# A change to a kernel

A Trainium2 kernel in Tile. Each change is traced through the code before it is run; then its result is given, and at the end why.

## The inputs

From the reference program:

~~~python
kernel_name = 'mk_xattn_seq_d1_seqx_r4_28c815'
~~~

The reference program's inputs, by name, type and shape:

~~~text
x: float32 [128, 128, 256]
ctx_1024: float32 [128, 128, 256]
L0_xattn_Wq: float32 [256, 256]
L0_xattn_bq: float32 [256]
L0_xattn_Wk: float32 [256, 256]
L0_xattn_bk: float32 [256]
L0_xattn_Wv: float32 [256, 256]
L0_xattn_bv: float32 [256]
L0_xattn_Wo: float32 [256, 256]
L0_xattn_bo: float32 [256]
L0_xattn_ln1_g: float32 [256]
L0_xattn_ln1_b: float32 [256]
L0_xattn_W1: float32 [256, 1024]
L0_xattn_b1: float32 [1024]
L0_xattn_W2: float32 [1024, 256]
L0_xattn_b2: float32 [256]
L0_xattn_ln2_g: float32 [256]
L0_xattn_ln2_b: float32 [256]
~~~

## The kernel

This version passes the check below.

~~~python
from contextlib import ExitStack
import concourse.bass as bass
import concourse.tile as tile
from concourse import mybir
from concourse.masks import make_identity
from concourse._compat import with_exitstack
F32 = mybir.dt.float32
AF = mybir.ActivationFunctionType
ALU = mybir.AluOpType
AX = mybir.AxisListType
P = 128
NEG_INF = -1e30
LN_EPS = 1e-5
@with_exitstack
def tile_cross_attention_block(
    ctx: ExitStack,
    tc: tile.TileContext,
    x: bass.AP,
    c: bass.AP,
    Wq: bass.AP,
    Wk: bass.AP,
    Wv: bass.AP,
    Wo: bass.AP,
    W1: bass.AP,
    W2: bass.AP,
    bq: bass.AP,
    bk: bass.AP,
    b1: bass.AP,
    bv: bass.AP,
    bo: bass.AP,
    b2: bass.AP,
    ln1_g: bass.AP,
    ln1_b: bass.AP,
    ln2_g: bass.AP,
    ln2_b: bass.AP,
    out: bass.AP,
):
    nc = tc.nc
    B, S, D = x.shape
    assert S == P
    DFF = W1.shape[1]
    H = 16
    DK = D // H
    KC = D // P
    FC = DFF // P
    TP = 2 * P
    NS = P // 32
    HH = H // 2
    NP = B // 2
    HP = P // 2
    QSCALE = 1.0 / DK ** 0.5
    ET = mybir.EngineType
    ctx.enter_context(
        tc.manual_schedule(engines={ET.PE, ET.DVE, ET.Activation, ET.Pool, ET.SP})
    )
    const = ctx.enter_context(tc.tile_pool(name="const", bufs=1))
    loads = ctx.enter_context(tc.tile_pool(name="loads", bufs=3))
    proj = ctx.enter_context(tc.tile_pool(name="proj", bufs=2))
    soft = ctx.enter_context(tc.tile_pool(name="soft", bufs=1))
    ffn = ctx.enter_context(tc.tile_pool(name="ffn", bufs=2))
    small = ctx.enter_context(tc.tile_pool(name="small", bufs=2))
    dram = ctx.enter_context(
        tc.tile_pool(name="dram", bufs=2, space=bass.MemoryType.DRAM)
    )
    psum = ctx.enter_context(tc.tile_pool(name="psum", bufs=1, space=bass.MemoryType.PSUM))
    states = {}
    blocks_of, tokens_of = {}, {}
    def load(ps, both="xc"):
        n = len(ps)
        for which in both:
            src = x if which == "x" else c
            t = loads.tile(
                [P, KC, n * 2 * NS, 32], F32, tag=f"{which}b{n}", name=f"{which}b_{ps[0]}",
                bufs=n,
            )
            blocks = src[2 * ps[0] : 2 * ps[0] + 2 * n].rearrange(
                "b (i t) (k j f) -> j t k (b i) f", t=32, k=KC, f=32
            )
            for j in range(NS):
                nc.sync.dma_start(t[32 * j : 32 * j + 32], blocks[j])
            for u, p in enumerate(ps):
                blocks_of[which, p] = t[:, :, u * 2 * NS : (u + 1) * 2 * NS]
    def load_tokens(g, us=slice(0, 4)):
        if g not in tokens_of:
            tokens_of[g] = loads.tile([P, 4, D], F32, tag="x", name=f"x_{g}", bufs=2)
        nc.sync.dma_start(
            tokens_of[g][:, us], x[4 * g + us.start : 4 * g + us.stop].rearrange("b p d -> p b d")
        )
    def weight(w, name):
        n = w.shape[0] // P
        t = const.tile([P, n, w.shape[1]], F32, tag=name, name=name)
        nc.sync.dma_start(t, w.rearrange("(k p) n -> p k n", p=P))
        return t
    def column(v, name):
        t = const.tile([P, v.shape[1]], F32, tag=name, name=name)
        nc.scalar.dma_start(t, v)
        return t
    def chunks(v, name):
        t = const.tile([P, KC], F32, tag=name, name=name)
        nc.scalar.dma_start(t, v.rearrange("o (k p) -> p (o k)", p=P))
        return t
    def row(v, name):
        t = const.tile([P, v.shape[1]], F32, tag=name, name=name)
        nc.sync.dma_start(t, v.to_broadcast([P, v.shape[1]]))
        return t
    load_tokens(0, slice(0, 2))
    wk = weight(Wk, "wk")
    wq = weight(Wq, "wq")
    c_first = const.tile([P, 4, D], F32, tag="c_first", name="c_first")
    nc.scalar.dma_start(c_first[:, 0:2], c[0:2].rearrange("b p d -> p b d"))
    bk_c = column(bk, "bk_c")
    bq_c = column(bq, "bq_c")
    wv = weight(Wv, "wv")
    load_tokens(0, slice(2, 4))
    nc.sync.dma_start(c_first[:, 2:4], c[2:4].rearrange("b p d -> p b d"))
    power = const.tile([P, 2, 1], F32, tag="power", name="power")
    nc.gpsimd.memset(power, -0.5)
    ident = const.tile([P, P], F32, tag="ident", name="ident")
    make_identity(nc, ident)
    table = const.tile([P, 2, 1], F32, tag="table", name="table")
    nc.scalar.activation(table, power, AF.Exp)
    wo = weight(Wo, "wo")
    bo_r = row(bo, "bo_r")
    bv_c = chunks(bv, "bv_c")
    b1_c = column(b1, "b1_c")
    g1_c = chunks(ln1_g, "g1_c")
    be1_c = chunks(ln1_b, "be1_c")
    load([2, 3])
    w1 = weight(W1, "w1")
    g1_r = row(ln1_g, "g1_r")
    be1_r = row(ln1_b, "be1_r")
    b2_r = row(b2, "b2_r")
    w2 = weight(W2, "w2")
    load_tokens(1)
    load([4, 5])
    g2_r = row(ln2_g, "g2_r")
    be2_r = row(ln2_b, "be2_r")
    be1b_r = const.tile([P, D], F32, tag="be1b_r", name="be1b_r")
    neg = const.tile([P, 2, HP], F32, tag="neg", name="neg")
    nc.gpsimd.memset(neg, 0.0)
    for part in (slice(0, HP), slice(HP, P)):
        nc.gpsimd.affine_select(
            out=neg[part, 1, :], in_=neg[part, 1, :], compare_op=ALU.is_gt, fill=NEG_INF,
            base=0, pattern=[[-1, HP]], channel_multiplier=1,
        )
    one = const.tile([1, P], F32, tag="one", name="one")
    nc.gpsimd.memset(one, 1.0)
    half4 = const.tile([P, 2, NS], F32, tag="half4", name="half4")
    half = const.tile([P, 2], F32, tag="half", name="half")
    nc.gpsimd.memset(half4, 1.0)
    for e in range(2):
        nc.gpsimd.affine_select(
            out=half4[:, e, :], in_=half4[:, e, :], compare_op=ALU.is_ge, fill=0.0,
            base=-DK * e, pattern=[[-32, NS]], channel_multiplier=1,
        )
        nc.gpsimd.affine_select(
            out=half4[:, e, :], in_=half4[:, e, :], compare_op=ALU.is_ge, fill=0.0,
            base=DK * e + DK - 1, pattern=[[32, NS]], channel_multiplier=-1,
        )
    nc.vector.tensor_reduce(half, half4, AX.X, ALU.add)
    vzs, vds = [], []
    for i in range(2):
        vz = const.tile([P, 2, HH, 4, DK], F32, tag=f"vz{i}", name=f"vz{i}")
        nc.gpsimd.memset(vz, 0.0)
        vzs.append(vz)
        vd = const.tile([P, 2, HH, 2, DK], F32, tag=f"vd{i}", name=f"vd{i}")
        nc.gpsimd.memset(vd, 0.0)
        vds.append(vd)
    cxT = const.tile([P, KC, 2, P], F32, tag="cxT", name="cxT")
    nc.gpsimd.memset(cxT, 0.0)
    bov_r = const.tile([P, D], F32, tag="bov_r", name="bov_r")
    turns = [0]
    def at_bank(i, name):
        return psum.tile([P, 512], F32, tag=f"b{i}", name=name)
    def bank(name):
        turns[0] += 1
        return at_bank(4 + turns[0] % 4, name)
    def transposed(src, name):
        pt = bank(name)
        for k in range(KC):
            for s in range(2):
                at = (2 * k + s) * P
                nc.tensor.transpose(
                    pt[:, at : at + P], src[:, s, k * P : (k + 1) * P], ident
                )
        return pt
    def across(dst, src, name, queue):
        n = src.shape[2]
        mid = dram.tile([NS, NS, 32, n], F32, tag=name[: name.index("_")], name=name)
        for i in range(NS):
            queue.dma_start(
                mid[i].rearrange("j b n -> b j n"), src[32 * i : 32 * i + 32]
            )
        queue.dma_start(dst, mid.rearrange("i j b n -> (j b) i n"))
    def tokens(p, which):
        st = states.setdefault(p, {})
        st[which + "T"] = proj.tile([P, KC, TP], F32, tag=which + "T", name=f"{which}T_{p}")
        nc.vector.transpose(
            st[which + "T"], blocks_of.pop((which, p)).rearrange("p k u f -> p k (u f)")
        )
    def add_bo(p):
        st = states[p]
        st["xb"] = proj.tile([P, 2, D], F32, tag="xb", name=f"xb_{p}")
        nc.gpsimd.tensor_tensor(
            st["xb"], tokens_of[p // 2][:, p % 2 * 2 : p % 2 * 2 + 2], bov_r[:, None, :].to_broadcast([P, 2, D]), ALU.add
        )
    def project(w, src, ps):
        for m in range(KC):
            for k in range(KC):
                nc.tensor.matmul(
                    ps[:, m * TP : (m + 1) * TP], w[:, k, m * P : (m + 1) * P], src[:, k, :],
                    start=(k == 0), stop=(k == KC - 1),
                )
        return ps
    def queries(p):
        st = states[p]
        st["qT"] = proj.tile([P, KC, TP], F32, tag="qT", name=f"qT_{p}")
        pq = project(wq, st["xT"], at_bank(4, f"pq_{p}") if p > 3 else bank(f"pq_{p}"))
        for m in range(KC):
            nc.scalar.activation(
                st["qT"][:, m, :], pq[:, m * TP : (m + 1) * TP], AF.Identity,
                bias=bqs_c[:, m : m + 1], scale=QSCALE,
            )
    def keys(p):
        st = states[p]
        st["kT"] = proj.tile([P, KC, 2, TP], F32, tag="kT", name=f"kT_{p}")
        pk = project(wk, st["cT"], at_bank(0, f"pk_{p}") if p > 3 else bank(f"pk_{p}"))
        for m in range(KC):
            for e in range(2):
                nc.scalar.activation(
                    st["kT"][:, m, e, :], pk[:, m * TP : (m + 1) * TP], AF.Identity,
                    bias=bkh[:, m, e : e + 1], scale=half[:, e : e + 1],
                )
    def values(p):
        st = states[p]
        pv = st["pv"] = at_bank(1, f"pv_{p}") if p > 3 else bank(f"pv_{p}")
        for s in range(2):
            for k in range(KC):
                nc.tensor.matmul(
                    pv[:, s * D : (s + 1) * D], st["cT"][:, k, s * P : (s + 1) * P], wv[:, k, :],
                    start=(k == 0), stop=(k == KC - 1),
                )
    def values_out(p):
        st = states[p]
        pv = st.pop("pv")
        st["vz"], st["vd"] = vzs[p % 2], vds[p % 2]
        for s in range(2):
            nc.scalar.copy(
                st["vz"][:, s, :, 0:4:3, :],
                pv[:, s * D : (s + 1) * D].rearrange("p (r e d) -> p r e d", e=2, d=DK),
            )
        for e in range(2):
            nc.scalar.copy(
                st["vd"][e * HP : (e + 1) * HP, :, :, e, :].rearrange("p s r d -> p (s r) d"),
                pv[:HP].rearrange("p (u e d) -> p u e d", e=2, d=DK)[:, :, e, :],
            )
    def wide(name):
        return soft.tile([P, NS * (H + HH) * 32], F32, tag="wide", name=name, bufs=4)
    def room(p, hi):
        st = states[p]
        if "sm" not in st:
            st["sm"] = wide(f"sm_{p}")
        at = H * P if not hi else 0
        n = P if hi else HP
        st["sm", hi] = st["sm"][:, at : at + H * n].rearrange("p (h j) -> p h j", j=n)
        st["nmx", hi] = small.tile([P, H], F32, tag=f"nmx{hi}", name=f"nmx{hi}_{p}")
    def scores(p, hi):
        st = states[p]
        n = P if hi else HP
        sps = [at_bank(r, f"pss{hi}_{p}_{r}") for r in range(NS)]
        for m in range(KC):
            for s in range(2):
                first = s * P
                for r in range(NS):
                    strip = slice(32 * r, 32 * r + 32)
                    nc.tensor.matmul(
                        sps[r][
                            s * HP : (s + 1) * HP, m * 2 * n : (m + 1) * 2 * n
                        ].rearrange("p (e j) -> p e j", e=2),
                        st["qT"][strip, m, first + hi * HP : first + hi * HP + HP],
                        st["kT"][strip, m, :, first : first + n],
                        start=True, stop=True,
                    )
        st["sps", hi] = sps
        room(p, hi)
    def scores_both(p):
        st = states[p]
        for hi in range(2):
            st["sps", hi] = [
                at_bank(r if hi else (6, 7, 4, 5)[r], f"pss{hi}_{p}_{r}") for r in range(NS)
            ]
            room(p, hi)
        one, two = (0, 1), (2, 3)
        for strips, hi, m in (
            (two, 0, 0), (one, 1, 0), (two, 0, 1), (one, 1, 1),
            (two, 1, 0), (two, 1, 1), (one, 0, 0), (one, 0, 1),
        ):
            n = P if hi else HP
            for s in range(2):
                for r in strips:
                    strip, first = slice(32 * r, 32 * r + 32), s * P
                    nc.tensor.matmul(
                        st["sps", hi][r][
                            s * HP : (s + 1) * HP, m * 2 * n : (m + 1) * 2 * n
                        ].rearrange("p (e j) -> p e j", e=2),
                        st["qT"][strip, m, first + hi * HP : first + hi * HP + HP],
                        st["kT"][strip, m, :, first : first + n],
                        start=True, stop=True,
                    )
    def mask(p, hi, rs):
        st = states[p]
        n = P if hi else HP
        no = neg.rearrange("p u j -> p (u j)") if hi else neg[:, 1, :]
        for r in rs:
            nc.vector.tensor_tensor(
                st["sm", hi][:, 4 * r : 4 * r + 4, :],
                st["sps", hi][r][:, : 4 * n].rearrange("p (n j) -> p n j", j=n),
                no[:, None, :].to_broadcast([P, 4, n]),
                ALU.add,
            )
    def maximum(p, hi, part):
        st = states[p]
        n = P if hi else HP
        sm, nmx = st["sm", hi], st["nmx", hi]
        nc.vector.tensor_reduce(nmx[:, part], sm[:, part, :], AX.X, ALU.max, negate=True)
        nc.gpsimd.tensor_tensor(
            sm[:, part, :], sm[:, part, :],
            nmx[:, part, None].to_broadcast([P, part.stop - part.start, n]), ALU.add,
        )
    def exponential(p, hi, part):
        sm = states[p]["sm", hi]
        nc.scalar.activation(sm[:, part, :], sm[:, part, :], AF.Exp)
    ALL, ONE, TWO = slice(0, H), slice(0, HH), slice(HH, H)
    def sums(p, hi, part):
        st = states[p]
        sm = st["sm", hi]
        n = sm.shape[2]
        su = small.tile([P, H], F32, tag=f"su{hi}", name=f"su{hi}_{p}_{part.start}")
        rs = small.tile([P, H], F32, tag=f"rs{hi}", name=f"rs{hi}_{p}_{part.start}")
        su, rs = su[:, part], rs[:, part]
        nc.vector.tensor_reduce(su, sm[:, part, :], AX.X, ALU.add)
        nc.vector.reciprocal(rs, su)
        nc.gpsimd.tensor_tensor(
            sm[:, part, :], sm[:, part, :],
            rs[:, :, None].to_broadcast([P, part.stop - part.start, n]), ALU.mult,
        )
    def turn(p, hi, t):
        st = states[p]
        if "tb" not in st:
            st["tb"] = wide(f"tb_{p}").rearrange("p (j n) -> p j n", j=NS)
        at = (t if hi else 2) * 256
        nc.vector.transpose(
            st["tb"][:, :, at : at + 256].rearrange("p j (n a) -> p n j a", a=32),
            st["sm", hi].rearrange("p h j -> p (h j)")[:, t * 1024 : (t + 1) * 1024].rearrange(
                "p (n j a) -> p n j a", j=NS, a=32
            ),
        )
    def bring(p, queue, which):
        st = states[p]
        if "pT" not in st:
            pT = st["pT whole"] = wide(f"pT_{p}").rearrange("p (i n) -> p i n", i=NS)
            st["pT"] = pT.rearrange("p i (n a) -> p i n a", a=32)
        for u in which:
            i, j = u // NS, u % NS
            queue.dma_start(
                st["pT whole"][32 * j : 32 * j + 32, i, :], st["tb"][32 * i : 32 * i + 32, j, :]
            )
    def turn_on_pe(p, hi, ts):
        st = states[p]
        sm = st["sm", hi].rearrange("p h j -> p (h j)")
        if "pT" not in st:
            pT = wide(f"pT_{p}").rearrange("p (i n) -> p i n", i=NS)
            st["pT"] = pT.rearrange("p i (n a) -> p i n a", a=32)
        for t in ts:
            pt = bank(f"ptp{hi}_{p}_{t}")
            for i in range(4):
                at = (4 * t + i) * P
                nc.tensor.transpose(pt[:, i * P : (i + 1) * P], sm[:, at : at + P], ident)
            n = 4 * t if hi else H + 4 * t
            nc.scalar.copy(
                st["pT"][:, :, n : n + 4, :].rearrange("p i n a -> p n i a"),
                pt.rearrange("p (n i a) -> p n i a", i=NS, a=32),
            )
    def weigh(p):
        st = states[p]
        pT = st.pop("pT")
        pc = at_bank(7, f"pc_{p}") if p > 1 else bank(f"pc_{p}")
        for m in range(KC):
            for s in range(2):
                at = (m * 2 + s) * P
                for j in range(NS):
                    nc.tensor.matmul(
                        pc[32 * j : 32 * j + 32, at : at + HP],
                        st["vd"][:, s, 4 * m + j].rearrange("p e d -> p (e d)"),
                        pT[:, 2 * s : 2 * s + 2, H + 2 * j + m, :],
                        start=True, stop=True,
                    )
            for s in range(2):
                at = (m * 2 + s) * P
                for e in range(2):
                    for j in range(NS):
                        nc.tensor.matmul(
                            pc[32 * j : 32 * j + 32, at + HP : at + P],
                            st["vz"][:, s, 4 * m + j, 2 * e : 2 * e + 2, :].rearrange(
                                "p e d -> p (e d)"
                            ),
                            pT[:, 2 * s : 2 * s + 2, 4 * j + 2 * m + e, :],
                            start=(e == 0), stop=(e == 1),
                        )
        st["pc"] = pc
    def context(p):
        pc = states[p].pop("pc").rearrange("p (u i) -> p u i", i=P)
        nc.scalar.copy(cxT.rearrange("p m s i -> p (m s) i")[:, :, 1:], pc[:, :, 1:])
    def attention_out(p):
        st = states[p]
        po = st["po"] = at_bank(5, f"po_{p}") if p > 1 else bank(f"po_{p}")
        for s in range(2):
            for k in range(KC):
                nc.tensor.matmul(
                    po[:, s * D : (s + 1) * D], cxT[:, k, s, :], wo[:, k, :],
                    start=(k == 0), stop=(k == KC - 1),
                )
    def stats(p, t, i):
        st = states[p]
        mv = st["mv", i] = small.tile([P, 2, 2], F32, tag=f"mv{i}", name=f"mv{i}_{p}")
        for s in range(2):
            bs = small.tile([P, 6], F32, tag="bs", name=f"bs{i}_{p}_{s}", bufs=4)
            nc.vector.bn_stats(bs, t[:, s])
            nc.vector.bn_aggr(mv[:, s], bs)
    def deviation(p, i):
        st = states[p]
        ve = small.tile([P, 2, 1], F32, tag=f"ve{i}", name=f"ve{i}_{p}")
        sd = st["sd", i] = small.tile([P, 2, 1], F32, tag=f"sd{i}", name=f"sd{i}_{p}")
        nc.gpsimd.tensor_scalar(ve, st["mv", i][:, :, 1:2], LN_EPS, None, ALU.add)
        nc.gpsimd.tensor_tensor(sd, ve, power, ALU.pow)
    def attention_sum(p):
        st = states[p]
        t1 = st["t1"] = ffn.tile([P, 2, D], F32, tag="t1", name=f"t1_{p}")
        nc.vector.tensor_tensor(
            t1, st.pop("po").rearrange("p (s d) -> p s d", s=2), st.pop("xb"), ALU.add
        )
    def attention_stats(p):
        stats(p, states[p]["t1"], 1)
        deviation(p, 1)
    def norm1(p):
        st = states[p]
        x1 = st["x1"] = ffn.tile([P, 2, D], F32, tag="x1", name=f"x1_{p}")
        t1, mv, sd = st.pop("t1"), st.pop(("mv", 1)), st.pop(("sd", 1))
        for s in range(2):
            if p != 1:
                nc.scalar.activation(
                    x1[:, s], t1[:, s], AF.Identity, bias=st["nb", 1][:, s], scale=sd[:, s]
                )
                continue
            nc.vector.tensor_scalar(
                x1[:, s], t1[:, s], mv[:, s, 0:1], sd[:, s], ALU.subtract, ALU.mult
            )
    def residual1(p):
        st = states[p]
        x1b = st["x1b"] = ffn.tile([P, 2, D], F32, tag="x1b", name=f"x1b_{p}", bufs=3)
        nc.gpsimd.tensor_tensor(
            x1b, st["x1"], g1_r[:, None, :].to_broadcast([P, 2, D]), ALU.mult
        )
        nc.gpsimd.tensor_tensor(
            x1b, x1b, be1b_r[:, None, :].to_broadcast([P, 2, D]), ALU.add
        )
    def shift(p, i):
        st = states[p]
        nb = st["nb", i] = small.tile([P, 2, 1], F32, tag=f"nb{i}", name=f"nb{i}_{p}")
        for s in range(2):
            nc.gpsimd.tensor_scalar(
                nb[:, s], st["mv", i][:, s, 0:1], st["sd", i][:, s], -1.0, ALU.mult, ALU.mult
            )
    def scale_and_shift(p):
        st = states[p]
        deviation(p, 2)
        shift(p, 2)
    def norm2(p):
        st = states[p]
        t2, sd, nb = st["t2"], st["sd", 2], st["nb", 2]
        for s in range(2):
            nc.scalar.activation(
                t2[:, s], t2[:, s], AF.Identity, bias=nb[:, s], scale=sd[:, s]
            )
    def finish(p):
        t2 = states[p]["t2"]
        nc.gpsimd.tensor_tensor(t2, t2, g2_r[:, None, :].to_broadcast([P, 2, D]), ALU.mult)
        nc.gpsimd.tensor_tensor(t2, t2, be2_r[:, None, :].to_broadcast([P, 2, D]), ALU.add)
    def norm_alone(t2, mean, sd):
        nc.vector.scalar_tensor_tensor(t2, t2, mean, g2_r, ALU.subtract, ALU.mult)
        nc.vector.scalar_tensor_tensor(t2, t2, sd, be2_r, ALU.mult, ALU.add)
    def store(p):
        nc.sync.dma_start(
            out[2 * p : 2 * p + 2].rearrange("b p d -> p b d"), states.pop(p)["t2"]
        )
    b1e_c = const.tile([P, FC], F32, tag="b1e_c", name="b1e_c")
    b1s = const.tile([P, DFF // NS], F32, tag="b1s", name="b1s")
    def fold_norm1():
        ps = bank("ps_b1")
        n = DFF // NS
        for k in range(KC):
            for j in range(NS):
                nc.tensor.matmul(
                    ps[32 * j : 32 * j + 1, :n].rearrange("o (p u) -> o p u", p=P),
                    be1_c[:, k : k + 1],
                    w1[:, k, j * n : (j + 1) * n].rearrange("d (u p) -> d p u", p=P),
                    start=(k == 0), stop=(k == KC - 1),
                )
        for j in range(NS):
            at = slice(32 * j, 32 * j + 1)
            nc.scalar.copy(b1s[at], ps[at, :n])
    def add_b1():
        for j in range(NS):
            nc.sync.dma_start(
                b1e_c[:, 2 * j : 2 * j + 2],
                b1s[32 * j : 32 * j + 1].rearrange("o (p u) -> o p u", p=P),
            )
    def scale_w1():
        for k in range(KC):
            nc.scalar.activation(
                w1[:, k, :], w1[:, k, :], AF.Identity, bias=0.0, scale=g1_c[:, k : k + 1]
            )
    def fold_values():
        ps = bank("ps_bv")
        for k in range(KC):
            nc.tensor.matmul(
                ps[:, :D], bvw[:, k, :], wo[:, k, :], start=(k == 0), stop=False
            )
        nc.tensor.matmul(ps[:, :D], one, bo_r[0:1], start=False, stop=True)
        return ps
    def add_values(ps):
        nc.scalar.copy(bov_r, ps[:, :D])
    def turn_x1(p, queue=nc.sync):
        st = states[p]
        tb = ffn.tile([P, NS, 4 * 32], F32, tag="tbx", name=f"tbx_{p}")
        nc.vector.transpose(
            tb.rearrange("p j (u a) -> p u j a", a=32),
            st["x1"].rearrange("p s (k j a) -> p (s k) j a", k=KC, a=32),
        )
        x1T = ffn.tile([P, NS, 4 * 32], F32, tag="x1T", name=f"x1T_{p}")
        across(x1T, tb, f"x1t_{p}", queue)
        st["x1T"] = x1T.rearrange("p i (s k a) -> p s i k a", s=2, k=KC)
    def turn_x1_on_pe(p):
        st = states[p]
        x1T = ffn.tile([P, NS, 4 * 32], F32, tag="x1T", name=f"x1T_{p}")
        st["x1T"] = x1T.rearrange("p i (s k a) -> p s i k a", s=2, k=KC)
        pt = transposed(st["x1"], f"ptn_{p}").rearrange(
            "p (k s i a) -> p k s i a", k=KC, s=2, i=NS
        )
        for k in range(KC):
            if p == 0:
                nc.scalar.activation(
                    st["x1T"][:, :, :, k, :], pt[:, k], AF.Identity,
                    bias=be1_c[:, k : k + 1], scale=g1_c[:, k : k + 1],
                )
            else:
                nc.scalar.copy(st["x1T"][:, :, :, k, :], pt[:, k])
    def hidden(p, fs, between=None):
        st = states[p]
        if fs[0] == 0:
            st["hT"] = ffn.tile([P, FC, TP], F32, tag="hT", name=f"hT_{p}", bufs=1)
        for f in fs[::2]:
            if p == 0:
                ph = bank(f"ph_{p}_{f}")
            else:
                ph = at_bank((2, 3, 4, 0)[f // 2], f"ph_{p}_{f}")
            for i in range(2):
                for k in range(KC):
                    nc.tensor.matmul(
                        ph[:, i * TP : (i + 1) * TP].rearrange("p (s i a) -> p s i a", s=2, a=32),
                        w1[:, k, (f + i) * P : (f + i + 1) * P], st["x1T"][:, :, :, k, :],
                        start=(k == 0), stop=(k == KC - 1),
                    )
            for i in range(2):
                nc.scalar.activation(
                    st["hT"][:, f + i, :], ph[:, i * TP : (i + 1) * TP], AF.Relu,
                    bias=(b1e_c if p else b1_c)[:, f + i : f + i + 1], scale=1.0,
                )
            if between:
                between(f)
    def second(p, s, fs=range(FC), pad=0):
        st = states[p]
        if s == 0 and fs[0] == 0:
            st["py"] = at_bank(6, f"py_{p}")
        for f in fs:
            nc.tensor.matmul(
                st["py"][:, s * D : (s + 1) * D], st["hT"][:, f, s * P : (s + 1) * P],
                w2[:, f, :], start=(f == 0), stop=(f == FC - 1),
            )
            for _ in range(pad):
                nc.tensor.nop(hint="pad", nofuse=True)
    def second_sum(p):
        st = states[p]
        t2 = st["t2"] = ffn.tile([P, 2, D], F32, tag="t2", name=f"t2_{p}")
        nc.vector.tensor_tensor(
            t2, st.pop("py").rearrange("p (s d) -> p s d", s=2), st.pop("x1b"), ALU.add
        )
    warm = bank("warm")
    for i in range(12):
        nc.tensor.transpose(warm[:, i % 4 * P : (i % 4 + 1) * P], ident, ident)
    states[0] = {}
    for which, first in (("c", c_first[:, 0:2]), ("x", tokens_of[0][:, 0:2])):
        st = states[0]
        st[which + "T"] = proj.tile([P, KC, TP], F32, tag=which + "T", name=f"{which}T_0")
        pt = transposed(first, f"pt{which}_0")
        nc.vector.tensor_copy(st[which + "T"].rearrange("p k i -> p (k i)"), pt)
    bkh = const.tile([P, KC, 2], F32, tag="bkh", name="bkh")
    for m in range(KC):
        nc.vector.tensor_scalar(bkh[:, m, :], half, bk_c[:, m : m + 1], None, ALU.mult)
    bqs_c = const.tile([P, KC], F32, tag="bqs_c", name="bqs_c")
    nc.vector.tensor_scalar(bqs_c, bq_c, QSCALE, None, ALU.mult)
    bvw = const.tile([P, KC, P], F32, tag="bvw", name="bvw")
    nc.vector.memset(bvw[:, :, 0:1], 0.0)
    nc.vector.tensor_copy(bvw[:, :, 1:], bv_c[:, :, None].to_broadcast([P, KC, P - 1]))
    st["kT"] = proj.tile([P, KC, 2, TP], F32, tag="kT", name="kT_0")
    for m in range(KC):
        pk = bank(f"pk_0_{m}")
        for k in range(KC):
            nc.tensor.matmul(
                pk[:, :TP], wk[:, k, m * P : (m + 1) * P], st["cT"][:, k, :],
                start=(k == 0), stop=(k == KC - 1),
            )
        for e in range(2):
            if m == 0:
                nc.scalar.activation(
                    st["kT"][:, m, e, :], pk[:, :TP], AF.Identity,
                    bias=bkh[:, m, e : e + 1], scale=half[:, e : e + 1],
                )
            else:
                nc.vector.tensor_scalar(
                    st["kT"][:, m, e, :], pk[:, :TP], half[:, e : e + 1],
                    bkh[:, m, e : e + 1], ALU.mult, ALU.add,
                )
    st["qT"] = proj.tile([P, KC, TP], F32, tag="qT", name="qT_0")
    for m in range(KC):
        pq = bank(f"pq_0_{m}")
        for k in range(KC):
            nc.tensor.matmul(
                pq[:, :TP], wq[:, k, m * P : (m + 1) * P], st["xT"][:, k, :],
                start=(k == 0), stop=(k == KC - 1),
            )
        if m == 0:
            nc.scalar.activation(
                st["qT"][:, m, :], pq[:, :TP], AF.Identity,
                bias=bqs_c[:, m : m + 1], scale=QSCALE,
            )
        else:
            nc.vector.tensor_scalar(
                st["qT"][:, m, :], pq[:, :TP], QSCALE, bqs_c[:, m : m + 1],
                ALU.mult, ALU.add,
            )
    A, B = (0, 1), (2, 3)
    scores(0, 1)
    states[1] = {}
    for which, first in (("x", tokens_of[0][:, 2:4]), ("c", c_first[:, 2:4])):
        st = states[1]
        st[which + "T"] = proj.tile([P, KC, TP], F32, tag=which + "T", name=f"{which}T_1")
        pt = transposed(first, f"pt{which}_1")
        nc.scalar.copy(st[which + "T"].rearrange("p k i -> p (k i)"), pt)
    values(0)
    values_out(0)
    mask(0, 1, A)
    maximum(0, 1, ONE)
    mask(0, 1, B)
    maximum(0, 1, TWO)
    exponential(0, 1, ONE)
    queries(1)
    scores(0, 0)
    mask(0, 0, A)
    mask(0, 0, B)
    maximum(0, 0, ALL)
    exponential(0, 1, TWO)
    sums(0, 1, ONE)
    keys(1)
    sums(0, 1, TWO)
    exponential(0, 0, ALL)
    values(1)
    ps_bv = fold_values()
    sums(0, 0, ALL)
    scores(1, 1)
    mask(1, 1, A)
    maximum(1, 1, ONE)
    turn_on_pe(0, 1, range(2))
    add_values(ps_bv)
    values_out(1)
    turn_on_pe(0, 1, range(2, 4))
    mask(1, 1, B)
    maximum(1, 1, TWO)
    add_bo(0)
    turn_on_pe(0, 0, range(2))
    tokens(2, "x")
    scores(1, 0)
    exponential(1, 1, ONE)
    weigh(0)
    context(0)
    mask(1, 0, A)
    mask(1, 0, B)
    maximum(1, 0, ALL)
    tokens(2, "c")
    exponential(1, 1, TWO)
    queries(2)
    attention_out(0)
    sums(1, 1, ONE)
    attention_sum(0)
    attention_stats(0)
    shift(0, 1)
    exponential(1, 0, ALL)
    sums(1, 1, TWO)
    keys(2)
    norm1(0)
    sums(1, 0, ALL)
    nc.gpsimd.tensor_tensor(be1b_r, be1_r, b2_r, ALU.add)
    values(2)
    values_out(2)
    def load_ahead(p):
        if p % 2 == 0 and p + 4 < NP:
            load([p + 4, p + 5], "x")
        if p % 2 == 1:
            if p + 3 < NP:
                load([p + 3, p + 4], "c")
            if 3 < p < NP - 1:
                load_tokens((p + 1) // 2)
    def low_scores(p):
        scores(p, 0)
        mask(p, 0, A)
        mask(p, 0, B)
        maximum(p, 0, ALL)
    EVERY = range(NS * NS)
    def third():
        p = 2
        scores(p, 1)
        mask(p, 1, A)
        maximum(p, 1, ONE)
        turn_x1_on_pe(0)
        turn_on_pe(1, 1, range(2))
        fold_norm1()
        add_b1()
        hidden(0, range(FC // 4))
        mask(p, 1, B)
        maximum(p, 1, TWO)
        exponential(p, 1, ONE)
        low_scores(p)
        hidden(0, range(FC // 4, FC // 2))
        turn_on_pe(1, 1, range(2, 4))
        turn_on_pe(1, 0, range(2))
        hidden(0, range(FC // 2, 3 * FC // 4))
        tokens(3, "x")
        add_bo(1)
        sums(p, 1, ONE)
        exponential(p, 1, TWO)
        tokens(3, "c")
        load_ahead(2)
        load_tokens(2)
        exponential(p, 0, ALL)
        sums(p, 1, TWO)
        weigh(p - 1)
        context(p - 1)
        queries(p + 1)
        sums(p, 0, ALL)
        add_bo(2)
        turn(p, 1, 0)
        turn(p, 1, 1)
        attention_out(p - 1)
        attention_sum(p - 1)
        turn(p, 0, 0)
        bring(p, nc.sync, EVERY[:8])
        attention_stats(p - 1)
        tokens(p + 2, "x")
        tokens(p + 2, "c")
        keys(p + 1)
        norm1(p - 1)
        turn_x1(p - 1)
        values(p + 1)
        values_out(p + 1)
        add_bo(p + 1)
        residual1(0)
        residual1(p - 1)
        hidden(0, range(3 * FC // 4, FC), lambda f: bring(p, nc.scalar, EVERY[8:]))
    LATE_FIRST = (*EVERY[8:], *EVERY[:8])
    def fourth():
        p = 3
        load_ahead(p)
        scores(p, 1)
        mask(p, 1, A)
        maximum(p, 1, ONE)
        second(0, 0)
        mask(p, 1, B)
        maximum(p, 1, TWO)
        exponential(p, 1, ONE)
        second(0, 1)
        tokens(p + 2, "c")
        sums(p, 1, ONE)
        exponential(p, 1, TWO)
        second_sum(0)
        sums(p, 1, TWO)
        weigh(p - 1)
        context(p - 1)
        scores(p, 0)
        scale_w1()
        nc.gpsimd.tensor_tensor(b1e_c, b1e_c, b1_c, ALU.add)
        queries(p + 1)
        mask(p, 0, A)
        mask(p, 0, B)
        maximum(p, 0, ALL)
        exponential(p, 0, ALL)
        turn(p, 1, 0)
        turn(p, 1, 1)
        attention_out(p - 1)
        attention_sum(p - 1)
        attention_stats(p - 1)
        shift(p - 1, 1)
        sums(p, 0, ALL)
        tokens(p + 2, "x")
        keys(p + 1)
        hidden(1, range(FC), lambda f: norm1(p - 1) if f == 2 else None)
        turn_x1(p - 1)
        turn(p, 0, 0)
        bring(p, nc.sync, LATE_FIRST)
        stats(0, states[0]["t2"], 2)
        scale_and_shift(0)
        norm2(0)
    def fifth():
        p = 4
        load_ahead(p)
        scores_both(p)
        mask(p, 0, B)
        mask(p, 1, A)
        maximum(p, 1, ONE)
        queries(p + 1)
        mask(p, 1, B)
        maximum(p, 1, TWO)
        exponential(p, 1, ONE)
        mask(p, 0, A)
        maximum(p, 0, ALL)
        keys(p + 1)
        exponential(p, 1, TWO)
        values(p)
        values_out(p)
        sums(p, 1, ONE)
        exponential(p, 0, ALL)
        sums(p, 1, TWO)
        sums(p, 0, ALL)
        tokens(p + 2, "x")
        tokens(p + 2, "c")
        second(1, 0)
        second(1, 1)
        turn(p, 1, 0)
        turn(p, 1, 1)
        turn(p, 0, 0)
        bring(p, nc.sync, LATE_FIRST)
        hidden(2, range(FC // 2))
    def step(p):
        last = p == NP - 1
        weigh(p - 2)
        context(p - 2)
        scores_both(p)
        second_sum(p - 4)
        residual1(p - 3)
        finish(p - 5)
        store(p - 5)
        add_bo(p - 1)
        load_ahead(p)
        mask(p, 0, B)
        mask(p, 1, A)
        maximum(p, 1, ONE)
        if not last:
            queries(p + 1)
        attention_out(p - 2)
        mask(p, 1, B)
        maximum(p, 1, TWO)
        exponential(p, 1, ONE)
        mask(p, 0, A)
        attention_sum(p - 2)
        attention_stats(p - 2)
        shift(p - 2, 1)
        maximum(p, 0, ALL)
        if not last:
            keys(p + 1)
        exponential(p, 1, TWO)
        values(p)
        stats(p - 4, states[p - 4]["t2"], 2)
        scale_and_shift(p - 4)
        values_out(p)
        sums(p, 1, ONE)
        exponential(p, 0, ALL)
        sums(p, 1, TWO)
        def between(f):
            if f == (FC // 2 if p == 5 else 2):
                norm1(p - 2)
        hidden(p - 3, range(FC // 2 if p == 5 else 0, FC), between)
        turn_x1(p - 2)
        norm2(p - 4)
        sums(p, 0, ALL)
        if p + 2 < NP:
            tokens(p + 2, "x")
            tokens(p + 2, "c")
        turn(p, 1, 0)
        turn(p, 1, 1)
        turn(p, 0, 0)
        bring(p, nc.sync, LATE_FIRST)
        pad = 7 if p in (28, 51) else 0
        second(p - 3, 0, pad=pad)
        second(p - 3, 1, pad=pad)
    third()
    fourth()
    fifth()
    for p in range(5, NP):
        step(p)
    p = NP - 1
    weigh(p - 1)
    context(p - 1)
    second_sum(p - 3)
    residual1(p - 2)
    finish(p - 4)
    add_bo(p)
    hidden(p - 2, range(2))
    attention_out(p - 1)
    attention_sum(p - 1)
    attention_stats(p - 1)
    shift(p - 1, 1)
    stats(p - 3, states[p - 3]["t2"], 2)
    scale_and_shift(p - 3)
    store(p - 4)
    hidden(p - 2, range(2, FC), lambda f: norm1(p - 1) if f == 4 else None)
    turn_x1(p - 1)
    norm2(p - 3)
    second(p - 2, 0)
    second(p - 2, 1)
    weigh(p)
    context(p)
    second_sum(p - 2)
    residual1(p - 1)
    finish(p - 3)
    hidden(p - 1, range(2))
    attention_out(p)
    attention_sum(p)
    attention_stats(p)
    shift(p, 1)
    stats(p - 2, states[p - 2]["t2"], 2)
    scale_and_shift(p - 2)
    store(p - 3)
    hidden(p - 1, range(2, FC), lambda f: norm1(p) if f == 4 else None)
    turn_x1(p)
    norm2(p - 2)
    residual1(p)
    finish(p - 2)
    second(p - 1, 0)
    second(p - 1, 1)
    store(p - 2)
    second_sum(p - 1)
    hidden(p, range(FC))
    stats(p - 1, states[p - 1]["t2"], 2)
    deviation(p - 1, 2)
    for s in range(2):
        norm_alone(states[p - 1]["t2"][:, s], states[p - 1]["mv", 2][:, s, 0:1], states[p - 1]["sd", 2][:, s])
    store(p - 1)
    st = states[NP - 1]
    t2 = ffn.tile([P, 2, D], F32, tag="t2", name="t2_last")
    for s in range(2):
        py = at_bank(6 + s, f"py_last_{s}")
        for f in range(FC):
            nc.tensor.matmul(
                py[:, :D], st["hT"][:, f, s * P : (s + 1) * P], w2[:, f, :],
                start=(f == 0), stop=(f == FC - 1),
            )
        nc.vector.tensor_tensor(t2[:, s], py[:, :D], st["x1b"][:, s], ALU.add)
        bs = small.tile([P, 6], F32, tag="bs", name=f"bs_last_{s}", bufs=4)
        mv = small.tile([P, 2], F32, tag="mvl", name=f"mv_last_{s}")
        nc.vector.bn_stats(bs, t2[:, s])
        nc.vector.bn_aggr(mv, bs)
        sd = small.tile([P, 1], F32, tag="sdl", name=f"sd_last_{s}")
        nc.vector.tensor_scalar(sd, mv[:, 1:2], LN_EPS, None, ALU.add)
        nc.gpsimd.tensor_tensor(sd, sd, power[:, 0], ALU.pow)
        norm_alone(t2[:, s], mv[:, 0:1], sd)
        nc.sync.dma_start(out[2 * NP - 2 + s], t2[:, s])
_PLAIN = ["x", "ctx_1024", "L0_xattn_Wq", "L0_xattn_Wk", "L0_xattn_Wv", "L0_xattn_Wo", "L0_xattn_W1", "L0_xattn_W2"]
_COLUMNS = ["L0_xattn_bq", "L0_xattn_bk", "L0_xattn_b1"]
_ROWS = ["L0_xattn_bv", "L0_xattn_bo", "L0_xattn_b2", "L0_xattn_ln1_g", "L0_xattn_ln1_b", "L0_xattn_ln2_g", "L0_xattn_ln2_b"]
_OUTS = [((128, 128, 256), "float32")]
def kernel(**inputs):
    import numpy as _np
    import concourse.bacc as _bacc
    import concourse.tile as _tile
    from concourse import mybir as _mybir
    from concourse.bass_utils import run_bass_kernel_spmd as _run
    nc = _bacc.Bacc("TRN2", target_bir_lowering=False, num_devices=1)
    arrays, args = {}, []
    for name in _PLAIN + _COLUMNS + _ROWS:
        a = _np.asarray(inputs[name])
        if name in _COLUMNS:
            a = a.reshape(-1, P).T
        elif name in _ROWS:
            a = a.reshape(1, -1)
        a = _np.ascontiguousarray(a)
        arrays[f"in_{name}_dram"] = a
        args.append(nc.dram_tensor(f"in_{name}_dram", a.shape, _mybir.dt.from_np(a.dtype), kind="ExternalInput").ap())
    for i, (shape, dtype) in enumerate(_OUTS):
        dt = _mybir.dt.from_np(_np.dtype(dtype))
        args.append(nc.dram_tensor(f"out_{i}_dram", shape, dt, kind="ExternalOutput").ap())
    with _tile.TileContext(nc) as tc:
        tile_cross_attention_block(tc, *args)
    r = _run(nc, [arrays], core_ids=[0])
    got = tuple(r.results[0][f"out_{i}_dram"] for i in range(len(_OUTS)))
    return got[0]
~~~

## The check

Each version is built for the chip and then run in the instruction-level simulator with its race detector on. The run must end, and the outputs must be finite and agree with the reference within bounds. A version can fail by a data race, a semaphore race, a deadlock, NaN or inf, wrong values, a read of memory that it has not written, or a refusal by the build. The simulator fills memory that was never written with NaN and refuses most reads of bytes that still belong to an earlier tile. Tile gives a tile its slot at its first write; tiles of one tag take their slots in the order in which the code first writes them, while other ready work may be reordered; a deadlock over slots is found when the kernel is built.

## Change 1, to the kernel above

~~~diff
--- before.py
+++ after.py
@@ -595,6 +595,93 @@
         nc.vector.tensor_tensor(
             t2, st.pop("py").rearrange("p (s d) -> p s d", s=2), st.pop("x1b"), ALU.add
         )
+    def mask_high(p, rs):
+        st = states[p]
+        for r in rs:
+            ps = st["sps", 1][r].rearrange("p (n j) -> p n j", j=P)
+            nc.vector.tensor_tensor(
+                ps[:, :, HP:], ps[:, :, HP:], neg[:, 1, None, :].to_broadcast([P, 4, HP]), ALU.add
+            )
+        for r in rs:
+            nc.vector.tensor_reduce(
+                st["nmx", 1][:, 4 * r : 4 * r + 4],
+                st["sps", 1][r].rearrange("p (n j) -> p n j", j=P), AX.X, ALU.max, negate=True,
+            )
+    def low_maximum(p):
+        st = states[p]
+        nc.vector.tensor_reduce(st["nmx", 0], st["sm", 0], AX.X, ALU.max, negate=True)
+    def exponential_by_head(p, hi, heads):
+        st = states[p]
+        sm, nmx = st["sm", hi], st["nmx", hi]
+        for h in heads:
+            src = st["sps", 1][h // 4][:, h % 4 * P : h % 4 * P + P] if hi else sm[:, h, :]
+            nc.scalar.activation(sm[:, h, :], src, AF.Exp, bias=nmx[:, h : h + 1], scale=1.0)
+    wt = const.tile([P, 4, FC // 2, P], F32, tag="wt", name="wt")
+    def combine_w2():
+        w = w2.rearrange("p (k e) (h d) -> p e h k d", e=2, h=2)
+        nc.gpsimd.tensor_tensor(wt[:, 0], w[:, 0, 1], w[:, 0, 0], ALU.subtract)
+        nc.gpsimd.tensor_tensor(wt[:, 1], w[:, 1, 1], wt[:, 0], ALU.subtract)
+        nc.gpsimd.tensor_tensor(wt[:, 2], w[:, 1, 1], w[:, 0, 1], ALU.subtract)
+        nc.gpsimd.tensor_tensor(wt[:, 3], w[:, 1, 0], wt[:, 1], ALU.subtract)
+    def combine_hidden(p, engines):
+        st = states[p]
+        h = st["hT"].rearrange("p (k e) (s t) -> p e s k t", e=2, s=2)
+        hs = st["hS"] = ffn.tile([P, 4, FC // 2, P], F32, tag="hS", name=f"hS_{p}", bufs=1)
+        one, two = engines
+        one.tensor_tensor(hs[:, 0], h[:, 0, 1], h[:, 1, 1], ALU.add)
+        two.tensor_tensor(hs[:, 2], h[:, 0, 0], h[:, 0, 1], ALU.subtract)
+        one.tensor_tensor(hs[:, 1], hs[:, 0], h[:, 0, 0], ALU.subtract)
+        two.tensor_tensor(hs[:, 3], h[:, 1, 0], hs[:, 1], ALU.subtract)
+    def second_by_seven(p):
+        st = states[p]
+        hT, hs = st["hT"], st["hS"]
+        py = st["py"] = at_bank(6, f"py_{p}")
+        pz = st["pz"] = at_bank(7, f"pz_{p}")
+        def product(out, left, right):
+            for k in range(FC // 2):
+                nc.tensor.matmul(
+                    out, left(k), right(k), start=(k == 0), stop=(k == FC // 2 - 1)
+                )
+        def raw(e, s):
+            return lambda k: hT[:, 2 * k + e, s * P : (s + 1) * P]
+        def weights(e, h):
+            return lambda k: w2[:, 2 * k + e, h * P : (h + 1) * P]
+        product(py[:, :P], raw(0, 0), weights(0, 0))
+        product(pz[:, :P], raw(1, 0), weights(1, 0))
+        product(pz[:, 2 * P : 3 * P], raw(1, 1), lambda k: wt[:, 3, k])
+        product(py[:, 3 * P :], lambda k: hs[:, 0, k], lambda k: wt[:, 0, k])
+        product(py[:, 2 * P : 3 * P], lambda k: hs[:, 2, k], lambda k: wt[:, 2, k])
+        product(py[:, P : 2 * P], lambda k: hs[:, 1, k], lambda k: wt[:, 1, k])
+        product(pz[:, P : 2 * P], lambda k: hs[:, 3, k], weights(1, 1))
+    def sum_of_seven(p):
+        st = states[p]
+        t2 = st["t2"] = ffn.tile([P, 2, D], F32, tag="t2", name=f"t2_{p}")
+        t = t2.rearrange("p s (h d) -> p (s h) d", h=2)
+        py, pz = st.pop("py"), st.pop("pz")
+        x1b = st.pop("x1b").rearrange("p s (h d) -> p (s h) d", h=2)
+        def add(to, of, at):
+            n = to.shape[1]
+            nc.vector.tensor_tensor(
+                to, of, py[:, None, at * P : (at + 1) * P].to_broadcast([P, n, P]), ALU.add
+            )
+        add(t, x1b, 0)
+        add(t[:, 1:], t[:, 1:], 1)
+        add(t[:, 2:], t[:, 2:], 2)
+        add(t[:, 1::2], t[:, 1::2], 3)
+        nc.vector.tensor_tensor(
+            t[:, :3], t[:, :3], pz[:, : 3 * P].rearrange("p (n d) -> p n d", d=P), ALU.add
+        )
+    def second_half(p, s):
+        st = states[p]
+        py = at_bank(6, f"py_{p}_{s}")
+        for f in range(FC):
+            nc.tensor.matmul(
+                py[:, :D], st["hT"][:, f, s * P : (s + 1) * P], w2[:, f, :],
+                start=(f == 0), stop=(f == FC - 1),
+            )
+        if s == 0:
+            st["t2"] = ffn.tile([P, 2, D], F32, tag="t2", name=f"t2_{p}")
+        nc.vector.tensor_tensor(st["t2"][:, s], py[:, :D], st["x1b"][:, s], ALU.add)
     warm = bank("warm")
     for i in range(12):
         nc.tensor.transpose(warm[:, i % 4 * P : (i % 4 + 1) * P], ident, ident)
@@ -844,110 +931,106 @@
         tokens(p + 2, "c")
         second(1, 0)
         second(1, 1)
+        combine_w2()
         turn(p, 1, 0)
         turn(p, 1, 1)
         turn(p, 0, 0)
         bring(p, nc.sync, LATE_FIRST)
         hidden(2, range(FC // 2))
+    ONES, TWOS = range(HH), range(HH, H)
+    POOL_ALONE = (nc.gpsimd, nc.gpsimd)
     def step(p):
         last = p == NP - 1
         weigh(p - 2)
         context(p - 2)
         scores_both(p)
-        second_sum(p - 4)
-        residual1(p - 3)
-        finish(p - 5)
-        store(p - 5)
+        if p > 6:
+            combine_hidden(p - 4, POOL_ALONE)
+        if p == 5:
+            second_sum(1)
         add_bo(p - 1)
         load_ahead(p)
         mask(p, 0, B)
-        mask(p, 1, A)
-        maximum(p, 1, ONE)
+        mask_high(p, A)
+        exponential_by_head(p, 1, ONES)
+        mask_high(p, B)
+        exponential_by_head(p, 1, TWOS)
+        mask(p, 0, A)
+        low_maximum(p)
+        if p > 5:
+            norm2(p - 5)
         if not last:
             queries(p + 1)
+        exponential_by_head(p, 0, range(H))
         attention_out(p - 2)
-        mask(p, 1, B)
-        maximum(p, 1, TWO)
-        exponential(p, 1, ONE)
-        mask(p, 0, A)
         attention_sum(p - 2)
         attention_stats(p - 2)
         shift(p - 2, 1)
-        maximum(p, 0, ALL)
         if not last:
             keys(p + 1)
-        exponential(p, 1, TWO)
         values(p)
-        stats(p - 4, states[p - 4]["t2"], 2)
-        scale_and_shift(p - 4)
         values_out(p)
         sums(p, 1, ONE)
-        exponential(p, 0, ALL)
         sums(p, 1, TWO)
-        def between(f):
-            if f == (FC // 2 if p == 5 else 2):
-                norm1(p - 2)
-        hidden(p - 3, range(FC // 2 if p == 5 else 0, FC), between)
-        turn_x1(p - 2)
-        norm2(p - 4)
         sums(p, 0, ALL)
+        residual1(p - 3)
+        if p > 6:
+            second_by_seven(p - 4)
+        elif p == 6:
+            second_half(2, 1)
+        norm1(p - 2)
+        hidden(p - 3, range(FC // 2 if p == 5 else 0, FC))
+        if p == 5:
+            second_half(2, 0)
         if p + 2 < NP:
             tokens(p + 2, "x")
             tokens(p + 2, "c")
+        turn_x1(p - 2)
         turn(p, 1, 0)
         turn(p, 1, 1)
         turn(p, 0, 0)
         bring(p, nc.sync, LATE_FIRST)
-        pad = 7 if p in (28, 51) else 0
-        second(p - 3, 0, pad=pad)
-        second(p - 3, 1, pad=pad)
+        finish(p - 5)
+        store(p - 5)
+        if p > 6:
+            sum_of_seven(p - 4)
+        stats(p - 4, states[p - 4]["t2"], 2)
+        scale_and_shift(p - 4)
     third()
     fourth()
     fifth()
     for p in range(5, NP):
         step(p)
+    BOTH = (nc.vector, nc.gpsimd)
+    def behind(p):
+        weigh(p)
+        context(p)
+        combine_hidden(p - 2, BOTH)
+        norm2(p - 3)
+        second_by_seven(p - 2)
+        attention_out(p)
+        attention_sum(p)
+        attention_stats(p)
+        shift(p, 1)
+        residual1(p - 1)
+        finish(p - 3)
+        store(p - 3)
+        sum_of_seven(p - 2)
+        stats(p - 2, states[p - 2]["t2"], 2)
+        scale_and_shift(p - 2)
+        hidden(p - 1, range(FC), lambda f: norm1(p) if f == 0 else None)
+        turn_x1(p)
     p = NP - 1
-    weigh(p - 1)
-    context(p - 1)
-    second_sum(p - 3)
-    residual1(p - 2)
-    finish(p - 4)
     add_bo(p)
-    hidden(p - 2, range(2))
-    attention_out(p - 1)
-    attention_sum(p - 1)
-    attention_stats(p - 1)
-    shift(p - 1, 1)
-    stats(p - 3, states[p - 3]["t2"], 2)
-    scale_and_shift(p - 3)
-    store(p - 4)
-    hidden(p - 2, range(2, FC), lambda f: norm1(p - 1) if f == 4 else None)
-    turn_x1(p - 1)
-    norm2(p - 3)
-    second(p - 2, 0)
-    second(p - 2, 1)
-    weigh(p)
-    context(p)
-    second_sum(p - 2)
-    residual1(p - 1)
-    finish(p - 3)
-    hidden(p - 1, range(2))
-    attention_out(p)
-    attention_sum(p)
-    attention_stats(p)
-    shift(p, 1)
-    stats(p - 2, states[p - 2]["t2"], 2)
-    scale_and_shift(p - 2)
-    store(p - 3)
-    hidden(p - 1, range(2, FC), lambda f: norm1(p) if f == 4 else None)
-    turn_x1(p)
+    behind(p - 1)
+    behind(p)
+    combine_hidden(p - 1, BOTH)
     norm2(p - 2)
+    second_by_seven(p - 1)
     residual1(p)
     finish(p - 2)
-    second(p - 1, 0)
-    second(p - 1, 1)
     store(p - 2)
-    second_sum(p - 1)
+    sum_of_seven(p - 1)
     hidden(p, range(FC))
     stats(p - 1, states[p - 1]["t2"], 2)
     deviation(p - 1, 2)
~~~

### Trace

1. Diff in order.
- Hunk 1 adds `mask_high` (DVE, in place in banks b0–b3), `low_maximum`, `exponential_by_head` (ACT, per-head bias), `wt` (const), `combine_w2` (Pool), `combine_hidden` (new tag `hS`, bufs=1), `second_by_seven` (b6, b7), `sum_of_seven` (DVE, tag `t2`) and `second_half` (b6, tag `t2`).
- Hunk 2 calls `combine_w2()` in `fifth`.
- In `step`, `second_sum` is kept only for p == 5, `finish(p-5)` and `store(p-5)` move to the end, `norm2` is delayed to p-5, and the second product runs one step later. `second_half(2, 0)` runs in step 5 and `second_half(2, 1)` in step 6.
- The tail becomes `behind` called twice, then a changed ending.

2. Sizes. `b1e_c[:, 2*j : 2*j+2]` for j below 4 gives FC = 8, DFF = 1024, and KC = 2 gives D = 256. `wt` and `hS` are 4·4·128·4 = 8192 B each. Per partition: const is about 63392 with `wt`, loads 24576, proj 24576, soft 49152, ffn 43008 with `hS`, small about 1600. The sum is about 206300 B, against about 208 KiB. It fits.

3. Is the seven-product algebra right? With A blocks by (s, e) and B blocks by (e, h): hs0 = a21+a22, hs1 = hs0−a11, hs2 = a11−a21, hs3 = a12−hs1. wt0 = b12−b11, wt1 = b22−wt0, wt2 = b22−b12, wt3 = b21−wt1. The products are py0 = a11b11, py1 = hs1·wt1, py2 = hs2·wt2, py3 = hs0·wt0, pz0 = a12b21, pz1 = hs3·b22, pz2 = a22·wt3. `sum_of_seven` adds py0 to all quarters, py1 to 1–3, py2 to 2–3, py3 to 1 and 3, and pz to 0–2. That is C11, C12, C21, C22 of Winograd's form, as needed.

4. Do products sharing a bank destroy each other's accumulation? Each `product` runs its four k matmuls to the end before the next starts. The Trainium skill's PSUM page says that `first_mm` clears bits, not data, so finished columns keep their values.

5. New softmax. `mask_high` has one PSUM input and the SBUF mask `neg`, fp32, output in PSUM: legal for VectorE. It masks only columns HP onward; the mask's other half is `neg[:, 0]`, all zeros, so nothing is lost. `nmx` is negated and serves as the bias of Exp, equal to the former Pool add. `low_maximum` follows both `mask(p, 0, B)` and `mask(p, 0, A)`, so `sm` is written first.

6. `hT` and `hS` (bufs=1) at p = 7: `hidden(3)` ran in step 6, `combine_hidden(3)` and `second_by_seven(3)` come before `hidden(4)` in step 7. At p = 5 and 6, `second_half(2, 0)` and `second_half(2, 1)` both precede `hidden(3)`. The hidden tiles are in order.

7. Banks. In a step, b6 and b7 hold low scores read by `mask(p, 0, A)`, and then py and pz read by `sum_of_seven` at the end. The next `weigh` then takes b7. In step 5, py_1 in b6 is read by `second_sum(1)` after `scores_both(5)` in the text. That DVE add sits ahead of the masks of p = 5 on DVE and needs no score, so PE waits and is released.

8. Tag `t2` has bufs=2 from the ffn pool. First writes in code order: t2_0 in `fourth` (`second_sum(0)`), t2_1 in step 5 (`second_sum(1)`), t2_2 in step 5 inside `second_half(2, 0)`: `if s == 0: st["t2"] = ffn.tile(... tag="t2" ...)` followed by the DVE add. t2_2 is the third tile, so it needs the slot of t2_0.

9. When is t2_0 released? Its last accessors are `finish(0)` on Pool and `store(0)` on `nc.sync`. `fourth` ends with `norm2(0)` and `fifth` has neither. Before the change, step 5 issued `finish(p - 5)` and `store(p - 5)` near its start. Now they stand after `bring(p, nc.sync, LATE_FIRST)`, well after `second_half(2, 0)`.

10. Is the late store reachable while the add of `second_half(2, 0)` waits? The order in step 5 after that add is: `tokens(7, ...)` on DVE; `turn_x1(3)`, a DVE transpose into `tbx` followed by `across` DMAs on `nc.sync`; three `turn(5, ...)` transposes on DVE; `bring(5, nc.sync, ...)`; `finish(0)` on Pool; `store(0)` on `nc.sync`.

11. Pool can reach `finish(0)`: its earlier work, sums and `residual1(2)`, does not need t2_2. SP cannot reach `store(0)`: the `across` DMA reads `tbx_3`, written by the DVE transpose of `turn_x1(3)`, and the `bring` DMAs read `tb_5`, written by the DVE `turn`. The DMA page of the Trainium skill says that a semaphore wait of a DMA happens on the issuing sequencer, so a DMA blocked at the front of SP holds `store(0)` behind it.

12. The DVE transposes stand behind the add on the same engine. The VectorE queue is strict FIFO by the skill. The cycle is: DVE add for t2_2 → slot of t2_0 → `store(0)` on SP → `across`/`bring` DMAs on SP → DVE `turn_x1(3)` → DVE add.

13. Could a scheduler lift the transposes ahead of the add? The kernel enters `tc.manual_schedule(engines={ET.PE, ET.DVE, ET.Activation, ET.Pool, ET.SP})`, naming both DVE and SP, so the written order is read as kept on both. How that call is built is not printed; this is the remaining doubt.

14. Other steps. For p = 6, `second_half(2, 1)` writes the existing t2_2. For p of 7 and up, `sum_of_seven(p-4)` comes after `store(p-5)`, so two slots suffice. `behind` also stores p-3 before summing p-2. `x1b` with three slots has at most two live tiles, and `x1` is read by `residual1(p-3)` before `norm1(p-2)`. The fault is confined to the transition step 5.

15. Weighing: arithmetic, space, banks and the steady loop close. The step-5 slot cycle on `t2` holds on every run if engine order is the written order, and nothing earlier fails. The forecast is a deadlock over slots, most likely reported while the kernel is built.

Verdict before the run: it deadlocks (chance of passing: 14 in 100).

### Result

The version deadlocked.

~~~text
DeadlockException: Deadlock detected!
Tile t2_2_1594 (needed by I-1595, InstTensorTensor from kernel.py::684) is waiting for a slot of tag 't2' of pool 'ffn' (bufs=2); all of that tag's slots are held by t2_0_973, t2_1_1446.
Tile pss0_6_0_1697 (needed by I-1732, InstMatmult from kernel.py::302) is waiting for a slot of tag 'b6' of pool 'psum' (bufs=1); all of that tag's slots are held by py_2_0_1585.
If the tiles on a line above must be live at the same time, raise bufs= for their tag or give some of them another tag.
  line 1083, in kernel: with _tile.TileContext(nc) as tc:
~~~

## Trying a fix

Steps 8 to 12 of the trace found this. In the message, `t2_2_1594` (I-1595, kernel.py::684) waits while `t2_0_973` and `t2_1_1446` hold both slots. I-1732 of `pss0_6_0_1697` waits behind `py_2_0_1585`, which that same add must read. One repair is to put `store(0)` ahead of `second_half(2, 0)` in step 5.

~~~diff
--- before.py
+++ after.py
@@ -949,4 +949,6 @@
         if p == 5:
             second_sum(1)
+            finish(0)
+            store(0)
         add_bo(p - 1)
         load_ahead(p)
@@ -991,6 +993,7 @@
         turn(p, 0, 0)
         bring(p, nc.sync, LATE_FIRST)
-        finish(p - 5)
-        store(p - 5)
+        if p > 5:
+            finish(p - 5)
+            store(p - 5)
         if p > 6:
             sum_of_seven(p - 4)
~~~

In step 5 `store(0)` now precedes the `across` and `bring` DMAs on SP, and `finish(0)` needs only `norm2(0)` from `fourth`. The slot of `t2_0` is then freed before `t2_2` asks for it, and b6 is released in turn. From step 7 each sum needs a tile stored one step earlier. No space is added. The remaining risk is a later fault, in the banks or the tail, that the build never reached. Chance of passing: 88 in 100.

The patched version passed the check.

The run confirms that the slot cycle is gone and that the check finds no later fault behind it; the patched version was not run on a chip. The patch cures the fault. It gives up the late `finish` and `store` in step 5 alone.

## Why change 1 failed

The deciding rule, stated under the check, is that a tile takes its slot at its first write, and tiles of one tag are first written in code order. Before change 1, `finish(p - 5)` and `store(p - 5)` ran near the start of the step, after `second_sum(p - 4)` and `residual1(p - 3)`, and no third `t2` tile was written first.

On a chip. The build stops while the instructions are being ordered, so no program exists and nothing reaches a chip.

The trace in hindsight. Steps 8 to 12 decided it and hold.

Step 13 left open how `manual_schedule` orders engines. The message shows that the oldest tile's release was not lifted ahead of the add; it prints no engine order. The trace did not mention the knock-on wait for b6 by the scores of pair 6.

To carry over. When a change moves the last use of a rotating tile later, or brings the first write of a newer tile of the same tag earlier, count the live tiles against `bufs` in the transition step too. Then check whether the use that frees the slot is queued behind work that waits, directly or through other engines, for the new tile.
